# A change to a kernel

A Trainium2 kernel in Tile for eight cores. Each change is traced through the code before it is run; then its result is given, and at the end why.

## The inputs

From the reference program:

~~~python
kernel_name = 'mk_decoder_postln_d1_seqx_r8_0bf160'
~~~

The reference program's inputs, by name, type and shape, before any split over the cores:

~~~text
x: bfloat16 [8, 128, 512]
ctx_4096: bfloat16 [8, 128, 512]
mask_1x1xSxS2_ff0: bfloat16 [1, 1, 128, 128]
L0_xattn_q_proj_w: bfloat16 [4096, 512]
L0_xattn_k_proj_w: bfloat16 [1024, 512]
L0_xattn_v_proj_w: bfloat16 [1024, 512]
L0_xattn_o_proj_w: bfloat16 [512, 4096]
L0_xattn_q_norm_w: bfloat16 [128]
L0_xattn_k_norm_w: bfloat16 [128]
L0_ffn_gate_w: bfloat16 [513, 3]
L0_ffn_gate_b: bfloat16 [3]
L0_ffn_w1: bfloat16 [3, 512, 512]
L0_ffn_b1: bfloat16 [3, 512]
L0_ffn_w2: bfloat16 [3, 512, 512]
L0_ffn_b2: bfloat16 [3, 512]
~~~

## The kernel

This version passes the check below.

~~~python
import numpy as np
import ml_dtypes
import concourse.bass as bass
from concourse import mybir
from concourse.kernels.custom_comms.mesh import (
    tile_mesh_allgather_device,
    tile_mesh_alltoall_device,
)
AX = ("core_a", "core_b", "hbm")
GROUPS = [list(range(8))]
ACT = mybir.ActivationFunctionType
ALU = mybir.AluOpType
X = mybir.AxisListType.X
BF = mybir.dt.bfloat16
F32 = mybir.dt.float32
def input_shard_spec():
    return {
        "x": (None, None, AX),
        "ctx_4096": (AX, None, None),
        "L0_xattn_q_proj_w": (AX, None),
        "L0_xattn_k_proj_w": (AX, None),
        "L0_xattn_v_proj_w": (AX, None),
        "L0_xattn_o_proj_w": (None, AX),
    }
def _constants():
    i = np.arange(128)
    eye = np.eye(128)
    block = np.where((i[:, None] % 16) == (i[None, :] % 16), 0.0, -1e30)
    cb = np.concatenate([eye, 2 * eye, block], axis=1).astype(ml_dtypes.bfloat16)
    ones = np.ones((128, 128))
    row0 = np.zeros((128, 128))
    row0[0] = 1
    vis = int(128 * 0.3)
    tv = np.zeros((128, 2))
    tv[vis:, 0] = 1.0 / ((128 - vis) * 512)
    tv[:vis, 1] = 1.0 / (vis * 512)
    cf = np.concatenate([ones, row0, tv], axis=1).astype(np.float32)
    return cb, cf
def kernel(tc, ins, outs):
    nc = tc.nc
    cb_np, cf_np = _constants()
    cb_dram = nc.inline_tensor(cb_np, name="consts_bf16")
    cf_dram = nc.inline_tensor(cf_np, name="consts_f32")
    x, ctx = ins["x"], ins["ctx_4096"]
    out = outs[0]
    with (
        tc.sbuf_pool(name="once", bufs=1) as pool,
        tc.sbuf_pool(name="work", bufs=3) as work,
        tc.psum_pool(name="ps", bufs=1) as ps,
        tc.manual_schedule(
            engines={
                mybir.EngineType.PE, mybir.EngineType.Activation, mybir.EngineType.DVE, mybir.EngineType.SP,
            }
        ),
    ):
        def after(inst, point):
            tc.add_manual_dep(
                inst.ins, point.ins.name,
                mybir.DependencyInfo(mybir.DependencyClass.Sync, mybir.DependencyReason.DATA),
                reason="spread the loads",
            )
        def pst(name, tag):
            bufs = {"q": 2, "s": 2, "o": 1, "x": 1, "m": 1}[tag]
            return ps.tile([128, 512], F32, name=name, tag=tag, bufs=bufs)
        tbank = ps.tile([128, 2, 512], BF, name="tbank")
        turn = [0]
        def bft(name, tag):
            if tag == "t":
                turn[0] ^= 1
                return tbank[:, turn[0], :]
            bufs = {"q": 2, "s": 2, "o": 1, "x": 1, "m": 1}[tag]
            return ps.tile([128, 1024], BF, name=name, tag=tag, bufs=bufs)
        chain = [None]
        def pl(inst):
            if chain[0] is not None:
                tc.add_manual_dep(
                    inst.ins, chain[0].name,
                    mybir.DependencyInfo(mybir.DependencyClass.NoSync, mybir.DependencyReason.DATA),
                    reason="Pool order",
                )
            chain[0] = inst.ins
            return inst
        def send(kind, dst, src, stream):
            def go():
                if kind == "gather":
                    tile_mesh_allgather_device(
                        tc, dst, src, "R p f -> S p R f", replica_groups=GROUPS, stream=stream
                    )
                else:
                    tile_mesh_alltoall_device(tc, dst, src, replica_groups=GROUPS, stream=stream)
            if chain[0] is None:
                go()
            else:
                with tc.issue_after(chain[0]):
                    go()
            for ins in reversed(nc.cur_bb.bb.instructions):
                if isinstance(ins, mybir.InstRemoteDMABroadcastHostgenTriggerAnt):
                    chain[0] = ins
                    break
        cb = pool.tile([128, 384], BF, name="cb")
        xs = pool.tile([128, 8, 64], BF, name="xs")
        cx = pool.tile([128, 512], BF, name="cx")
        wk = pool.tile([128, 512], BF, name="wk")
        wv = pool.tile([128, 512], BF, name="wv")
        wq = pool.tile([128, 4, 512], BF, name="wq")
        wo = pool.tile([128, 4, 512], BF, name="wo")
        cf = pool.tile([128, 258], F32, name="cf")
        msk = pool.tile([128, 128], BF, name="msk")
        w1 = pool.tile([128, 3, 4, 512], BF, name="w1")
        w2 = pool.tile([128, 3, 4, 512], BF, name="w2")
        nw = pool.tile([128, 2], BF, name="nw")
        b1 = pool.tile([128, 3, 4], BF, name="b1")
        b2 = pool.tile([1, 3 * 512], BF, name="b2")
        gw = pool.tile([128, 4, 3], BF, name="gw")
        gl = pool.tile([1, 6], BF, name="gl")
        nc.sync.dma_start(out=xs[:], in_=x.rearrange("b c l -> c b l"))
        nc.scalar.dma_start(out=cb[:], in_=cb_dram[:, :])
        nc.sync.dma_start(out=cx[:], in_=ctx[0])
        nc.scalar.dma_start(out=wk[:], in_=ins["L0_xattn_k_proj_w"][:, :])
        nc.scalar.dma_start(out=wv[:], in_=ins["L0_xattn_v_proj_w"][:, :])
        nc.sync.dma_start(
            out=wq[:], in_=ins["L0_xattn_q_proj_w"].rearrange("(h d) i -> d h i", h=4)
        )
        nc.sync.dma_start(out=nw[:, 0:1], in_=ins["L0_xattn_q_norm_w"][:].unsqueeze(1))
        nc.sync.dma_start(out=nw[:, 1:2], in_=ins["L0_xattn_k_norm_w"][:].unsqueeze(1))
        nc.sync.dma_start(out=msk[:], in_=ins["mask_1x1xSxS2_ff0"][0, 0])
        def load(dst, src_ap, point):
            after(nc.sync.dma_start(out=dst, in_=src_ap), point)
        ident, ident2, block = cb[:, 0:128], cb[:, 128:256], cb[:, 256:384]
        ones_f, row0_f, tv = cf[:, 0:128], cf[:, 128:256], cf[:, 256:258]
        mhalf = pool.tile([128, 8], F32, name="mhalf")
        nc.vector.memset(mhalf[:], -0.5)
        base_e = pool.tile([128, 3], F32, name="base_e")
        nc.vector.memset(base_e[:], float(np.e))
        ones_row = pool.tile([1, 128], BF, name="ones_row")
        nc.vector.memset(ones_row[:], 1.0)
        ones_col = pool.tile([128, 1], BF, name="ones_col")
        nc.vector.memset(ones_col[:], 1.0)
        nc.scalar.preload_act_table_set("exp_and_others")
        xr = pool.tile([128, 4, 8, 16], BF, name="xr")
        nc.vector.tensor_copy(xr[:], xs[:].rearrange("c n (g l) -> c g n l", g=4))
        xrf = xr[:].rearrange("c g n l -> c g (n l)")
        def xg(g):
            return xrf[:, g, :]
        def transposes(src, name, tag):
            t = bft(name, tag)
            for k in range(4):
                nc.tensor.transpose(t[:, 128 * k : 128 * (k + 1)], src(k), ident)
            return t[:, 0:512].rearrange("p (k d) -> p k d", k=4)
        sm = pool.tile([128, 4, 128], F32, name="sm")
        nmx = pool.tile([128, 4], F32, name="nmx")
        p1 = pool.tile([128, 4, 128], BF, name="p1")
        sum1 = pool.tile([128, 4], F32, name="sum1")
        r1 = pool.tile([128, 4], F32, name="r1")
        pn1 = pool.tile([128, 4, 128], BF, name="pn1")
        pt1 = pool.tile([128, 512], BF, name="pt1")
        xt = pool.tile([128, 4, 128], BF, name="xt")
        ysend = pool.tile([128, 8, 64], BF, name="ysend")
        grs = []
        for hf in range(2):
            gr = pst(f"gr{hf}", "s")
            for g in (0, 1):
                nc.tensor.matmul(
                    gr[:, 128 * g : 128 * (g + 1)], xg(2 * hf + g), xg(2 * hf + g), start=True, stop=True
                )
            grs.append(gr)
        cxt = pool.tile([128, 4, 128], BF, name="cxt")
        cx_ps = transposes(lambda k: cx[:, 128 * k : 128 * (k + 1)], "cx_ps", "o")
        nc.scalar.copy(cxt[:], cx_ps)
        cxa = pool.tile([128, 8, 512], BF, name="cxa")
        send("gather", cxa[:], cxt[:].rearrange("p k t -> p (k t)"), "ctx")
        cxa_v = cxa[:].rearrange("p r (k t) -> p r k t", k=4)
        xt_ps = transposes(xg, "xt_ps", "t")
        for hf in range(2):
            hs = slice(2 * hf, 2 * hf + 2)
            nc.vector.scalar_tensor_tensor(
                sm[:, hs, :], grs[hf][:, 0:256].rearrange("p (g m) -> p g m", g=2),
                float(1.0 / np.sqrt(128.0)), block.unsqueeze(1).broadcast_to([128, 2, 128]),
                ALU.mult, ALU.add,
            )
            nc.vector.tensor_reduce(nmx[:, hs], sm[:, hs, :], X, ALU.max, negate=True)
            for g in (2 * hf, 2 * hf + 1):
                nc.scalar.activation(
                    p1[:, g, :], sm[:, g, :], ACT.Exp, bias=nmx[:, g : g + 1], accum_out=sum1[:, g : g + 1]
                )
        nc.vector.tensor_copy(xt[:], xt_ps)
        wkv = pool.tile([128, 4, 256], BF, name="wkv")
        wk_ps = transposes(lambda k: wk[:, 128 * k : 128 * (k + 1)], "wk_ps", "m")
        wv_ps = transposes(lambda k: wv[:, 128 * k : 128 * (k + 1)], "wv_ps", "o")
        y_pss, pt_pss = [], []
        for hf in range(2):
            y_ps = pst(f"y_ps{hf}", "q")
            nc.tensor.matmul(
                y_ps[:, 0:256], ident2, xrf[:, 2 * hf : 2 * hf + 2].rearrange("c g f -> c (g f)"),
                start=True, stop=False,
            )
            y_pss.append(y_ps)
        for hf in range(2):
            hs = slice(2 * hf, 2 * hf + 2)
            nc.vector.reciprocal(r1[:, hs], sum1[:, hs])
            for g in (2 * hf, 2 * hf + 1):
                nc.vector.tensor_scalar(pn1[:, g, :], p1[:, g, :], r1[:, g : g + 1], None, ALU.mult)
        nc.scalar.copy(wkv[:, :, 0:128], wk_ps)
        for hf in range(2):
            pt_ps = bft(f"pt_ps{hf}", "t")
            for g in (2 * hf, 2 * hf + 1):
                nc.tensor.transpose(pt_ps[:, 128 * (g % 2) : 128 * (g % 2 + 1)], pn1[:, g, :], ident)
            nc.vector.tensor_copy(pt1[:, 256 * hf : 256 * (hf + 1)], pt_ps[:, 0:256])
        for hf in range(2):
            for g in (2 * hf, 2 * hf + 1):
                gs = slice(128 * g, 128 * (g + 1))
                nc.tensor.matmul(
                    y_pss[hf][:, 128 * (g % 2) : 128 * (g % 2 + 1)], xt[:, g, :], pt1[:, gs],
                    start=False, stop=(g % 2 == 1),
                )
            y_out = ysend[:].rearrange("c n (g l) -> c g n l", g=4)[:, 2 * hf : 2 * hf + 2]
            y_in = y_pss[hf][:, 0:256].rearrange("c (g n l) -> c g n l", g=2, n=8)
            if hf:
                y_done = nc.vector.tensor_copy(y_out, y_in)
            else:
                nc.scalar.copy(y_out, y_in)
        nc.scalar.copy(wkv[:, :, 128:256], wv_ps)
        yr = pool.tile([128, 8, 64], BF, name="yr")
        send("a2a", yr[:], ysend[:], "y")
        load(wo[:], ins["L0_xattn_o_proj_w"].rearrange("(a n) j -> n a j", a=4), y_done)
        nwf = pool.tile([128, 1], F32, name="nwf")
        nc.vector.tensor_scalar(nwf[:], nw[:, 0:1], float(1.0 / np.sqrt(128.0)), None, ALU.mult)
        nc.vector.tensor_tensor(nwf[:], nwf[:], nw[:, 1:2], ALU.mult)
        wqt = pool.tile([128, 4, 4, 128], BF, name="wqt")
        for h in range(4):
            t = transposes(lambda k, h=h: wq[:, h, 128 * k : 128 * (k + 1)], f"wq_ps{h}", "t" if h % 2 else "m")
            if h % 2:
                nc.scalar.copy(wqt[:, h], t)
            else:
                nc.vector.tensor_copy(wqt[:, h], t)
        kv = pool.tile([128, 8, 256], BF, name="kv")
        ksq = pool.tile([128, 8], F32, name="ksq")
        krs = pool.tile([128, 8], F32, name="krs")
        kn = pool.tile([128, 8, 128], BF, name="kn")
        kt = pool.tile([128, 8, 128], BF, name="kt")
        def kv_proj(bp):
            kp = pst(f"kv_ps{bp}", "q" if bp < 2 else "s")
            for j in range(2):
                for k in range(4):
                    nc.tensor.matmul(
                        kp[:, 256 * j : 256 * (j + 1)], cxa_v[:, 2 * bp + j, k, :], wkv[:, k, :],
                        start=(k == 0), stop=(k == 3),
                    )
            nc.scalar.copy(kv[:, 2 * bp : 2 * bp + 2, :].rearrange("p b f -> p (b f)"), kp[:])
        def k_squares(bp):
            for b in (2 * bp, 2 * bp + 1):
                junk = work.tile([128, 128], BF, name="junk")
                nc.vector.scalar_tensor_tensor(
                    junk[:], kv[:, b, 0:128], 1.0 / 128, kv[:, b, 0:128], ALU.mult, ALU.mult,
                    accum_out=ksq[:, b : b + 1],
                )
        def k_scale(q):
            c4 = slice(4 * q, 4 * q + 4)
            nc.vector.tensor_scalar(ksq[:, c4], ksq[:, c4], 1e-5, None, ALU.add)
            pl(nc.gpsimd.tensor_tensor(krs[:, c4], ksq[:, c4], mhalf[:, 0:4], ALU.pow))
            for b in range(4 * q, 4 * q + 4):
                if b % 2:
                    nc.scalar.activation(kn[:, b, :], kv[:, b, 0:128], ACT.Copy, scale=krs[:, b : b + 1])
                else:
                    nc.vector.tensor_scalar(kn[:, b, :], kv[:, b, 0:128], krs[:, b : b + 1], None, ALU.mult)
        def k_transpose(q):
            t = bft(f"kt_ps{q}", "t")
            for j in range(4):
                nc.tensor.transpose(t[:, 128 * j : 128 * (j + 1)], kn[:, 4 * q + j, :], ident)
            nc.vector.tensor_scalar(
                kt[:, 4 * q : 4 * q + 4, :].rearrange("p b t -> p (b t)"), t[:, 0:512], nwf[:], None, ALU.mult
            )
        wot = pool.tile([128, 4, 4, 128], BF, name="wot")
        def wo_transpose(h):
            t = transposes(lambda k: wo[:, k, 128 * h : 128 * (h + 1)], f"wo_ps{h}", "o" if h % 2 else "m")
            if h % 2:
                nc.scalar.copy(wot[:, h], t)
            else:
                nc.vector.tensor_copy(wot[:, h], t)
        def stats(src, name):
            st = pool.tile([128, 6], F32, name=name + "_st")
            nc.vector.bn_stats(st[:], src)
            mv = pool.tile([128, 2], F32, name=name + "_mv")
            nc.vector.bn_aggr(mv[:], st[:])
            return mv
        def rstd(mv, name):
            ve = pool.tile([128, 1], F32, name=name + "_ve")
            rs = pool.tile([128, 1], F32, name=name + "_rs")
            nc.vector.tensor_scalar(ve[:], mv[:, 1:2], 1e-5, None, ALU.add)
            pl(nc.gpsimd.tensor_tensor(rs[:], ve[:], mhalf[:, 0:1], ALU.pow))
            return rs
        kv_proj(0)
        yrf = yr[:].rearrange("p r l -> p (r l)")
        mv1 = stats(yrf, "ln1")
        yc = pool.tile([128, 512], BF, name="yc")
        nc.vector.tensor_scalar(yc[:], yrf, mv1[:, 0:1], None, ALU.subtract)
        yt = pool.tile([128, 4, 128], BF, name="yt")
        yt_ps = transposes(lambda k: yc[:, 128 * k : 128 * (k + 1)], "yt_ps", "t")
        yt_done = nc.vector.tensor_copy(yt[:], yt_ps)
        ev1 = pool.tile([128, 1], F32, name="ev1")
        nc.vector.tensor_scalar(ev1[:], mv1[:, 1:2], 1e-5, 1e-5, ALU.add, ALU.mult)
        ya = pool.tile([128, 8, 512], BF, name="ya")
        send("gather", ya[:], yt[:].rearrange("p k t -> p (k t)"), "x1")
        ya_v = ya[:].rearrange("p r (k t) -> p r k t", k=4)
        va = pool.tile([128, 8, 1], F32, name="va")
        send("gather", va[:], ev1[:], "var")
        rs1 = rstd(mv1, "ln1")
        kv_proj(1)
        k_squares(0)
        kv_proj(2)
        k_squares(1)
        k_scale(0)
        wo_transpose(0)
        wo_transpose(1)
        kv_proj(3)
        k_transpose(0)
        wo_transpose(2)
        k_squares(2)
        wo_transpose(3)
        k_squares(3)
        k_scale(1)
        woa = []
        for h in range(4):
            w = pool.tile([128, 8, 512], BF, name=f"woa{h}")
            send("gather", w[:], wot[:, h].rearrange("p k n -> p (k n)"), f"wo{h}")
            woa.append(w)
        x1f = pool.tile([128, 512], F32, name="x1f")
        x1h = pool.tile([128, 512], BF, name="x1h")
        x1l = pool.tile([128, 512], BF, name="x1l")
        nc.vector.tensor_scalar(x1f[:], yrf, mv1[:, 0:1], rs1[:], ALU.subtract, ALU.mult)
        nc.vector.tensor_copy(x1h[:], x1f[:])
        nc.vector.tensor_tensor(x1l[:], x1f[:], x1h[:], ALU.subtract)
        xo = pst("xo", "x")
        qts, q2s, sps, rqs, pes, smes, pns, pts = {}, {}, {}, {}, {}, {}, {}, {}
        ots, oas = {}, {}
        def u_q(u):
            h, th = divmod(u, 2)
            qp = pst(f"q_ps{u}", "q")
            for k in range(4):
                nc.tensor.matmul(
                    qp[:], wqt[:, h, k, :], ya_v[:, 4 * th : 4 * th + 4, k, :], start=(k == 0), stop=(k == 3)
                )
            qt = work.tile([128, 512], BF, name="qt", bufs=4)
            q2 = work.tile([128, 512], BF, name="q2", bufs=3)
            nc.scalar.copy(qt[:], qp[:])
            pl(nc.gpsimd.tensor_tensor(q2[:], qt[:], qt[:], ALU.mult))
            qts[u], q2s[u] = qt, q2
        def u_sumsq(u):
            th = u % 2
            qs = pst(f"qs{u}", "m")
            for i in range(4):
                nc.tensor.matmul(
                    qs[:, i : i + 1], q2s[u][:, 128 * i : 128 * (i + 1)], ones_col[:], start=True, stop=True
                )
            qms = work.tile([128, 4], F32, name="qms")
            nc.vector.scalar_tensor_tensor(
                qms[:], qs[:, 0:4], 1.0 / 128, va[:, 4 * th : 4 * th + 4, 0], ALU.mult, ALU.add
            )
            rq = work.tile([128, 4], F32, name="rq")
            pl(nc.gpsimd.tensor_tensor(rq[:], qms[:], mhalf[:, 0:4], ALU.pow))
            rqs[u] = rq
        def u_scores(u):
            th = u % 2
            sp = pst(f"s_ps{u}", "s")
            for i in range(4):
                nc.tensor.matmul(
                    sp[:, 128 * i : 128 * (i + 1)], qts[u][:, 128 * i : 128 * (i + 1)], kt[:, 4 * th + i, :],
                    start=True, stop=True,
                )
            sps[u] = sp
        def u_softmax(u):
            sl = work.tile([128, 4, 128], F32, name="sl", bufs=2)
            for i in range(4):
                nc.vector.scalar_tensor_tensor(
                    sl[:, i, :], sps[u][:, 128 * i : 128 * (i + 1)], rqs[u][:, i : i + 1], msk[:],
                    ALU.mult, ALU.add,
                )
            nm = work.tile([128, 4], F32, name="nm")
            nc.vector.tensor_reduce(nm[:], sl[:], X, ALU.max, negate=True)
            pe = work.tile([128, 4, 128], BF, name="pe")
            sme = work.tile([128, 4], F32, name="sme")
            for i in range(4):
                nc.scalar.activation(
                    pe[:, i, :], sl[:, i, :], ACT.Exp, bias=nm[:, i : i + 1], accum_out=sme[:, i : i + 1]
                )
            pes[u], smes[u] = pe, sme
        def u_norm(u):
            rse = work.tile([128, 4], F32, name="rse")
            nc.vector.reciprocal(rse[:], smes[u][:])
            pn = work.tile([128, 4, 128], BF, name="pn")
            for i in range(4):
                nc.vector.tensor_scalar(pn[:, i, :], pes[u][:, i, :], rse[:, i : i + 1], None, ALU.mult)
            pns[u] = pn
        def u_transpose(u):
            tp = bft(f"p_ps{u}", "t")
            for i in range(4):
                nc.tensor.transpose(tp[:, 128 * i : 128 * (i + 1)], pns[u][:, i, :], ident)
            pt = work.tile([128, 512], BF, name="pt")
            nc.vector.tensor_copy(pt[:], tp[:, 0:512])
            pts[u] = pt
        def u_av(u):
            h, th = divmod(u, 2)
            if th == 0:
                ots[h] = pool.tile([128, 8, 128], BF, name=f"ot{h}")
            op = pst(f"o_ps{u}", "o")
            for i in range(4):
                nc.tensor.matmul(
                    op[:, 128 * i : 128 * (i + 1)], kv[:, 4 * th + i, 128:256],
                    pts[u][:, 128 * i : 128 * (i + 1)], start=True, stop=True,
                )
            done = nc.scalar.copy(
                ots[h][:, 4 * th : 4 * th + 4, :].rearrange("p b t -> p (b t)"), op[:]
            )
            if th == 1:
                oas[h] = pool.tile([128, 8, 128], BF, name=f"oa{h}")
                send("a2a", oas[h][:], ots[h][:], f"o{h}")
            return done
        def o_proj(h, lo, hi):
            for r in range(lo, hi):
                nc.tensor.matmul(
                    xo[:], oas[h][:, r, :], woa[h][:, r, :], start=False, stop=(h == 3 and r == 7)
                )
        u_q(0)
        k_transpose(1)
        u_q(1)
        nc.tensor.matmul(xo[:], ident, x1h[:], start=True, stop=False)
        nc.tensor.matmul(xo[:], ident, x1l[:], start=False, stop=False)
        u_sumsq(0)
        filler = {5: [(0, 0, 4)], 6: [(0, 4, 8)], 7: [(1, 0, 4)], 8: [(1, 4, 8)]}
        ffn_loads = {
            3: [(w1, "L0_ffn_w1", 2), (w1, "L0_ffn_w1", 0)],
            4: [(w1, "L0_ffn_w1", 1), (w2, "L0_ffn_w2", 2)],
            5: [(w2, "L0_ffn_w2", 0), (w2, "L0_ffn_w2", 1)],
        }
        for s in range(9):
            if s + 1 < 8:
                u_sumsq(s + 1)
            if s < 8:
                u_scores(s)
            if s + 2 < 8:
                u_q(s + 2)
            if s < 8:
                u_softmax(s)
            for f in filler.get(s, ()):
                o_proj(*f)
            if s >= 1:
                u_norm(s - 1)
                u_transpose(s - 1)
                done = u_av(s - 1)
                for dst, src_name, e in ffn_loads.get(s, ()):
                    load(dst[:, e], ins[src_name][e].rearrange("(k p) f -> p k f", p=128), done)
                if s == 3:
                    load(cf[:], cf_dram[:, :], done)
                    load(b1[:], ins["L0_ffn_b1"].rearrange("e (k p) -> p e k", p=128), done)
                    load(b2[:], ins["L0_ffn_b2"][:, :].flatten().unsqueeze(0), done)
                    load(gw[:], ins["L0_ffn_gate_w"][0:512, :].rearrange("(k p) e -> p k e", p=128), done)
                    load(gl[:, 0:3], ins["L0_ffn_gate_w"][512:513, :], done)
                    load(gl[:, 3:6], ins["L0_ffn_gate_b"][:].unsqueeze(0), done)
        nc.scalar.preload_act_table_set("gelu_and_others")
        o_proj(2, 0, 8)
        b1f = pool.tile([128, 3, 4], F32, name="b1f")
        nc.vector.tensor_copy(b1f[:], b1[:])
        b1h = pool.tile([128, 4], F32, name="b1h")
        nc.vector.tensor_scalar(b1h[:], b1[:, 2, :], 0.5, None, ALU.mult)
        gp = pool.tile([128, 8], F32, name="gp")
        nc.vector.memset(gp[:], -1.0)
        o_proj(3, 0, 8)
        yes = {}
        for e, tag in ((2, "s"), (0, "s"), (1, "m")):
            yes[e] = pst(f"ye_ps{e}", tag)
            nc.tensor.matmul(
                yes[e][:], ones_row[:], b2[:, 512 * e : 512 * (e + 1)], start=True, stop=False
            )
        mv2 = stats(xo[:], "ln2")
        rs2 = rstd(mv2, "ln2")
        x2b = pool.tile([128, 512], BF, name="x2b")
        x2t = pool.tile([128, 4, 128], BF, name="x2t")
        nc.vector.tensor_scalar(x2b[:], xo[:], mv2[:, 0:1], rs2[:], ALU.subtract, ALU.mult)
        x2_ps = transposes(lambda k: x2b[:, 128 * k : 128 * (k + 1)], "x2_ps", "t")
        nc.vector.tensor_copy(x2t[:], x2_ps)
        x2f = pool.tile([128, 512], F32, name="x2f")
        nc.vector.tensor_scalar(x2f[:], xo[:], mv2[:, 0:1], rs2[:], ALU.subtract, ALU.mult)
        ra = pool.tile([128, 1], F32, name="ra")
        nc.vector.tensor_reduce(ra[:], x2f[:], X, ALU.add, apply_absolute_value=True)
        tvr = pool.tile([128, 2], F32, name="tvr")
        nc.vector.tensor_scalar(tvr[:], tv, ra[:], None, ALU.mult)
        hps = {}
        def expert_in(e, tag):
            hps[e] = pst(f"h_ps{e}", tag)
            for f in range(4):
                for k in range(4):
                    nc.tensor.matmul(
                        hps[e][:, 128 * f : 128 * (f + 1)], w1[:, e, k, 128 * f : 128 * (f + 1)],
                        x2t[:, k, :], start=(k == 0), stop=(k == 3),
                    )
        ats = {e: pool.tile([128, 4, 128], BF, name=f"at{e}") for e in range(3)}
        def expert_act(e):
            for f in range(4):
                hsl = hps[e][:, 128 * f : 128 * (f + 1)]
                at = ats[e][:, f, :]
                if e == 0:
                    nc.scalar.activation(at, hsl, ACT.Tanh, bias=b1f[:, 0, f : f + 1])
                elif e == 1:
                    nc.scalar.activation(at, hsl, ACT.Gelu, bias=b1f[:, 1, f : f + 1])
                else:
                    th = work.tile([128, 128], F32, name="th")
                    nc.scalar.activation(th[:], hsl, ACT.Tanh, bias=b1h[:, f : f + 1], scale=0.5)
                    hb = work.tile([128, 128], F32, name="hb")
                    nc.vector.tensor_scalar(hb[:], hsl, b1f[:, 2, f : f + 1], 0.5, ALU.add, ALU.mult)
                    nc.vector.scalar_tensor_tensor(at, th[:], 1.0, hb[:], ALU.add, ALU.mult)
        def expert_out(e):
            for f in range(4):
                nc.tensor.matmul(yes[e][:], ats[e][:, f, :], w2[:, e, f, :], start=False, stop=(f == 3))
        expert_in(2, "q")
        rp = pst("r_ps", "o")
        for k in range(4):
            nc.tensor.matmul(rp[:, 2:5], x2t[:, k, :], gw[:, k, :], start=(k == 0), stop=(k == 3))
        nc.tensor.matmul(rp[:, 5:11], ones_row[:], gl[:], start=True, stop=True)
        nc.tensor.matmul(rp[:, 0:2], ones_f, tvr[:], start=True, stop=True)
        expert_act(2)
        expert_in(0, "q")
        expert_act(0)
        rr = pool.tile([128, 16], F32, name="rr")
        nc.vector.tensor_copy(rr[:, 0:11], rp[:, 0:11])
        ratio = pool.tile([128, 1], F32, name="ratio")
        nc.vector.tensor_scalar(ratio[:], rr[:, 1:2], 1e-8, None, ALU.add)
        nc.vector.reciprocal(ratio[:], ratio[:])
        nc.vector.tensor_tensor(ratio[:], ratio[:], rr[:, 0:1], ALU.mult)
        lg = pool.tile([128, 3], F32, name="lg")
        nc.vector.scalar_tensor_tensor(lg[:], rr[:, 5:8], ratio[:], rr[:, 8:11], ALU.mult, ALU.add)
        nc.vector.tensor_tensor(lg[:], lg[:], rr[:, 2:5], ALU.add)
        lmx = pool.tile([128, 1], F32, name="lmx")
        nc.vector.tensor_reduce(lmx[:], lg[:], X, ALU.max)
        nc.vector.tensor_scalar(lg[:], lg[:], lmx[:], None, ALU.subtract)
        pl(nc.gpsimd.tensor_tensor(gp[:, 0:3], base_e[:], lg[:], ALU.pow))
        expert_in(1, "q")
        expert_act(1)
        expert_out(2)
        gsum = pool.tile([128, 1], F32, name="gsum")
        nc.vector.tensor_reduce(gsum[:], gp[:, 0:3], X, ALU.add)
        nc.vector.reciprocal(gsum[:], gsum[:])
        nc.vector.tensor_scalar(gp[:, 0:3], gp[:, 0:3], gsum[:], None, ALU.mult)
        top = pool.tile([128, 8], F32, name="top")
        nc.vector.max(top[:], gp[:])
        p0_ps = pst("p0_ps", "o")
        nc.tensor.matmul(p0_ps[:, 0:4], row0_f, gp[:, 0:4], start=True, stop=True)
        expert_out(0)
        den = pool.tile([128, 1], F32, name="den")
        nc.vector.scalar_tensor_tensor(den[:], top[:, 0:1], 1e-8, top[:, 1:2], ALU.add, ALU.add)
        nc.vector.reciprocal(den[:], den[:])
        tw = pool.tile([128, 2], F32, name="tw")
        nc.vector.tensor_scalar(tw[:], top[:, 0:2], den[:], None, ALU.mult)
        p0 = pool.tile([128, 4], F32, name="p0")
        nc.vector.tensor_copy(p0[:], p0_ps[:, 0:4])
        cc = pool.tile([128, 3], F32, name="cc")
        nc.vector.tensor_tensor(cc[:, 0:2], p0[:, 1:3], p0[:, 0:2], ALU.is_gt)
        nc.vector.tensor_tensor(cc[:, 2:3], p0[:, 2:3], p0[:, 0:1], ALU.is_gt)
        rk = pool.tile([128, 3], F32, name="rk")
        nc.vector.tensor_tensor(rk[:, 0:1], cc[:, 0:1], cc[:, 2:3], ALU.add)
        nc.vector.scalar_tensor_tensor(rk[:, 1:2], cc[:, 1:2], 1.0, cc[:, 0:1], ALU.add, ALU.subtract)
        nc.vector.scalar_tensor_tensor(rk[:, 2:3], rk[:, 0:1], -1.0, rk[:, 1:2], ALU.mult, ALU.subtract)
        nc.vector.tensor_scalar(rk[:, 2:3], rk[:, 2:3], 3.0, None, ALU.add)
        g1 = pool.tile([128, 3], F32, name="g1")
        nc.vector.tensor_scalar(g1[:], rk[:], 0.0, tw[:, 0:1], ALU.is_equal, ALU.mult)
        g2 = pool.tile([128, 3], F32, name="g2")
        nc.vector.tensor_scalar(g2[:], rk[:], 1.0, tw[:, 1:2], ALU.is_equal, ALU.mult)
        gg = pool.tile([128, 3], F32, name="gg")
        nc.vector.tensor_tensor(gg[:], g1[:], g2[:], ALU.add)
        expert_out(1)
        acc = x2f
        for e in (2, 0, 1):
            nxt = pool.tile([128, 512], F32, name=f"acc{e}")
            nc.vector.scalar_tensor_tensor(nxt[:], yes[e][:], gg[:, e : e + 1], acc[:], ALU.mult, ALU.add)
            acc = nxt
        mv3 = stats(acc[:], "ln3")
        rs3 = rstd(mv3, "ln3")
        for hf in range(2):
            res = pool.tile([128, 256], BF, name=f"res{hf}")
            cs = slice(256 * hf, 256 * (hf + 1))
            nc.vector.tensor_scalar(res[:], acc[:, cs], mv3[:, 0:1], rs3[:], ALU.subtract, ALU.mult)
            alls = pool.tile([128, 8, 256], BF, name=f"alls{hf}")
            send("gather", alls[:], res[:], f"out{hf}")
            (nc.scalar if hf else nc.sync).dma_start(
                out=out[:, :, cs].rearrange("b c l -> c b l"), in_=alls[:]
            )
~~~

## The check

Each version is built for the chip and then run in the instruction-level simulator with its race detector on. The run must end, and the outputs must be finite and agree with the reference within bounds. A version can fail by a data race, a semaphore race, a deadlock, NaN or inf, wrong values, a read of memory that it has not written, or a refusal by the build. The simulator fills memory that was never written with NaN and refuses most reads of bytes that still belong to an earlier tile. Tile gives a tile its slot at its first write; tiles of one tag take their slots in the order in which the code first writes them, while other ready work may be reordered; a deadlock over slots is found when the kernel is built. The race detector takes semaphore waits and drains, with what follows from them, as order. Queue order serves between TensorE's matmuls and transposes, except in the row-tile case below; on another engine it does not order a compute instruction's write after an earlier compute instruction's read, whatever the distance. It also counts as data races, when nothing orders them, two engines on one PSUM bank and 32-partition quadrant, reads included; two matmuls from different row tiles of one tiling mode into one bank and quadrant; and two Pool instructions in which different Q7 cores both read or both write the same 16 partitions, the cores being counted from each operand's start partition. A wait on an engine's compute instruction covers its earlier compute instructions. Most reads of SBUF or PSUM bytes last written under another tensor's name are refused, padding included.

## Change 1, to the kernel above

~~~diff
--- before.py
+++ after.py
@@ -117,7 +117,7 @@
         nc.scalar.dma_start(out=cb[:], in_=cb_dram[:, :])
         nc.sync.dma_start(out=cx[:], in_=ctx[0])
         nc.scalar.dma_start(out=wk[:], in_=ins["L0_xattn_k_proj_w"][:, :])
-        nc.scalar.dma_start(out=wv[:], in_=ins["L0_xattn_v_proj_w"][:, :])
+        nc.sync.dma_start(out=wv[:], in_=ins["L0_xattn_v_proj_w"][:, :])
         nc.sync.dma_start(
             out=wq[:], in_=ins["L0_xattn_q_proj_w"].rearrange("(h d) i -> d h i", h=4)
         )
@@ -132,11 +132,13 @@
         nc.vector.memset(mhalf[:], -0.5)
         base_e = pool.tile([128, 3], F32, name="base_e")
         nc.vector.memset(base_e[:], float(np.e))
+        epst = pool.tile([128, 1], F32, name="epst")
+        nc.vector.memset(epst[:], 1e-5)
         ones_row = pool.tile([1, 128], BF, name="ones_row")
         nc.vector.memset(ones_row[:], 1.0)
         ones_col = pool.tile([128, 1], BF, name="ones_col")
         nc.vector.memset(ones_col[:], 1.0)
-        nc.scalar.preload_act_table_set("exp_and_others")
+        nc.scalar.preload_act_table_set("natural_log_exp_and_others")
         xr = pool.tile([128, 4, 8, 16], BF, name="xr")
         nc.vector.tensor_copy(xr[:], xs[:].rearrange("c n (g l) -> c g n l", g=4))
         xrf = xr[:].rearrange("c g n l -> c g (n l)")
@@ -186,7 +188,6 @@
         nc.vector.tensor_copy(xt[:], xt_ps)
         wkv = pool.tile([128, 4, 256], BF, name="wkv")
         wk_ps = transposes(lambda k: wk[:, 128 * k : 128 * (k + 1)], "wk_ps", "m")
-        wv_ps = transposes(lambda k: wv[:, 128 * k : 128 * (k + 1)], "wv_ps", "o")
         y_pss, pt_pss = [], []
         for hf in range(2):
             y_ps = pst(f"y_ps{hf}", "q")
@@ -219,6 +220,7 @@
                 y_done = nc.vector.tensor_copy(y_out, y_in)
             else:
                 nc.scalar.copy(y_out, y_in)
+        wv_ps = transposes(lambda k: wv[:, 128 * k : 128 * (k + 1)], "wv_ps", "o")
         nc.scalar.copy(wkv[:, :, 128:256], wv_ps)
         yr = pool.tile([128, 8, 64], BF, name="yr")
         send("a2a", yr[:], ysend[:], "y")
@@ -227,14 +229,15 @@
         nc.vector.tensor_scalar(nwf[:], nw[:, 0:1], float(1.0 / np.sqrt(128.0)), None, ALU.mult)
         nc.vector.tensor_tensor(nwf[:], nwf[:], nw[:, 1:2], ALU.mult)
         wqt = pool.tile([128, 4, 4, 128], BF, name="wqt")
-        for h in range(4):
-            t = transposes(lambda k, h=h: wq[:, h, 128 * k : 128 * (k + 1)], f"wq_ps{h}", "t" if h % 2 else "m")
+        def wq_transpose(h):
+            t = transposes(lambda k: wq[:, h, 128 * k : 128 * (k + 1)], f"wq_ps{h}", "t" if h % 2 else "m")
             if h % 2:
                 nc.scalar.copy(wqt[:, h], t)
             else:
                 nc.vector.tensor_copy(wqt[:, h], t)
         kv = pool.tile([128, 8, 256], BF, name="kv")
         ksq = pool.tile([128, 8], F32, name="ksq")
+        kln = pool.tile([128, 8], F32, name="kln")
         krs = pool.tile([128, 8], F32, name="krs")
         kn = pool.tile([128, 8, 128], BF, name="kn")
         kt = pool.tile([128, 8, 128], BF, name="kt")
@@ -256,8 +259,8 @@
                 )
         def k_scale(q):
             c4 = slice(4 * q, 4 * q + 4)
-            nc.vector.tensor_scalar(ksq[:, c4], ksq[:, c4], 1e-5, None, ALU.add)
-            pl(nc.gpsimd.tensor_tensor(krs[:, c4], ksq[:, c4], mhalf[:, 0:4], ALU.pow))
+            nc.scalar.activation(kln[:, c4], ksq[:, c4], ACT.Ln, bias=epst[:])
+            nc.scalar.activation(krs[:, c4], kln[:, c4], ACT.Exp, scale=-0.5)
             for b in range(4 * q, 4 * q + 4):
                 if b % 2:
                     nc.scalar.activation(kn[:, b, :], kv[:, b, 0:128], ACT.Copy, scale=krs[:, b : b + 1])
@@ -289,49 +292,61 @@
             nc.vector.tensor_scalar(ve[:], mv[:, 1:2], 1e-5, None, ALU.add)
             pl(nc.gpsimd.tensor_tensor(rs[:], ve[:], mhalf[:, 0:1], ALU.pow))
             return rs
+        wq_transpose(0)
+        wq_transpose(1)
         kv_proj(0)
         yrf = yr[:].rearrange("p r l -> p (r l)")
         mv1 = stats(yrf, "ln1")
         yc = pool.tile([128, 512], BF, name="yc")
         nc.vector.tensor_scalar(yc[:], yrf, mv1[:, 0:1], None, ALU.subtract)
-        yt = pool.tile([128, 4, 128], BF, name="yt")
+        yt = pool.tile([128, 514], BF, name="yt")
+        nc.vector.tensor_scalar(
+            yt[:, 512:514].bitcast(F32), mv1[:, 1:2], 1e-5, 1e-5, ALU.add, ALU.mult
+        )
         yt_ps = transposes(lambda k: yc[:, 128 * k : 128 * (k + 1)], "yt_ps", "t")
-        yt_done = nc.vector.tensor_copy(yt[:], yt_ps)
-        ev1 = pool.tile([128, 1], F32, name="ev1")
-        nc.vector.tensor_scalar(ev1[:], mv1[:, 1:2], 1e-5, 1e-5, ALU.add, ALU.mult)
-        ya = pool.tile([128, 8, 512], BF, name="ya")
-        send("gather", ya[:], yt[:].rearrange("p k t -> p (k t)"), "x1")
-        ya_v = ya[:].rearrange("p r (k t) -> p r k t", k=4)
+        nc.vector.tensor_copy(yt[:, 0:512].rearrange("p (k t) -> p k t", k=4), yt_ps)
+        ya = pool.tile([128, 8, 514], BF, name="ya")
+        send("gather", ya[:], yt[:], "x1")
+        ya_v = ya[:, :, 0:512].rearrange("p r (k t) -> p r k t", k=4)
         va = pool.tile([128, 8, 1], F32, name="va")
-        send("gather", va[:], ev1[:], "var")
-        rs1 = rstd(mv1, "ln1")
-        kv_proj(1)
-        k_squares(0)
-        kv_proj(2)
-        k_squares(1)
-        k_scale(0)
-        wo_transpose(0)
-        wo_transpose(1)
-        kv_proj(3)
-        k_transpose(0)
-        wo_transpose(2)
-        k_squares(2)
-        wo_transpose(3)
-        k_squares(3)
-        k_scale(1)
-        woa = []
-        for h in range(4):
-            w = pool.tile([128, 8, 512], BF, name=f"woa{h}")
-            send("gather", w[:], wot[:, h].rearrange("p k n -> p (k n)"), f"wo{h}")
-            woa.append(w)
+        ln1 = pool.tile([128, 1], F32, name="ln1")
+        rs1 = pool.tile([128, 1], F32, name="rs1")
+        nc.scalar.activation(ln1[:], mv1[:, 1:2], ACT.Ln, bias=epst[:])
+        nc.scalar.activation(rs1[:], ln1[:], ACT.Exp, scale=-0.5)
         x1f = pool.tile([128, 512], F32, name="x1f")
         x1h = pool.tile([128, 512], BF, name="x1h")
         x1l = pool.tile([128, 512], BF, name="x1l")
+        kv_proj(1)
+        k_squares(0)
+        wq_transpose(2)
+        k_squares(1)
+        k_scale(0)
+        kv_proj(2)
+        k_transpose(0)
+        wq_transpose(3)
+        wo_transpose(0)
+        k_squares(2)
+        kv_proj(3)
+        wo_transpose(1)
+        k_squares(3)
+        k_scale(1)
         nc.vector.tensor_scalar(x1f[:], yrf, mv1[:, 0:1], rs1[:], ALU.subtract, ALU.mult)
-        nc.vector.tensor_copy(x1h[:], x1f[:])
-        nc.vector.tensor_tensor(x1l[:], x1f[:], x1h[:], ALU.subtract)
+        pl(nc.gpsimd.tensor_copy(x1h[:], x1f[:]))
+        pl(nc.gpsimd.tensor_tensor(x1l[:], x1f[:], x1h[:], ALU.subtract))
+        wo_transpose(2)
+        wo_transpose(3)
+        k_transpose(1)
+        woa = []
+        def wo_send(hp):
+            w = pool.tile([128, 8, 1024], BF, name=f"woa{hp}")
+            send(
+                "gather", w[:], wot[:, 2 * hp : 2 * hp + 2].rearrange("p h k n -> p (h k n)"), f"wo{hp}"
+            )
+            woa.append(w[:].rearrange("p r (h j) -> p r h j", h=2))
+        wo_send(0)
+        wo_send(1)
         xo = pst("xo", "x")
-        qts, q2s, sps, rqs, pes, smes, pns, pts = {}, {}, {}, {}, {}, {}, {}, {}
+        qts, q2s, sps, rqs, pes, smes, pns, tps, pts = ({} for _ in range(9))
         ots, oas = {}, {}
         def u_q(u):
             h, th = divmod(u, 2)
@@ -340,8 +355,8 @@
                 nc.tensor.matmul(
                     qp[:], wqt[:, h, k, :], ya_v[:, 4 * th : 4 * th + 4, k, :], start=(k == 0), stop=(k == 3)
                 )
-            qt = work.tile([128, 512], BF, name="qt", bufs=4)
-            q2 = work.tile([128, 512], BF, name="q2", bufs=3)
+            qt = work.tile([128, 512], BF, name="qt", bufs=5)
+            q2 = work.tile([128, 512], BF, name="q2", bufs=4)
             nc.scalar.copy(qt[:], qp[:])
             pl(nc.gpsimd.tensor_tensor(q2[:], qt[:], qt[:], ALU.mult))
             qts[u], q2s[u] = qt, q2
@@ -352,11 +367,11 @@
                 nc.tensor.matmul(
                     qs[:, i : i + 1], q2s[u][:, 128 * i : 128 * (i + 1)], ones_col[:], start=True, stop=True
                 )
-            qms = work.tile([128, 4], F32, name="qms")
+            qms = work.tile([128, 4], F32, name="qms", bufs=4)
             nc.vector.scalar_tensor_tensor(
                 qms[:], qs[:, 0:4], 1.0 / 128, va[:, 4 * th : 4 * th + 4, 0], ALU.mult, ALU.add
             )
-            rq = work.tile([128, 4], F32, name="rq")
+            rq = work.tile([128, 4], F32, name="rq", bufs=4)
             pl(nc.gpsimd.tensor_tensor(rq[:], qms[:], mhalf[:, 0:4], ALU.pow))
             rqs[u] = rq
         def u_scores(u):
@@ -395,8 +410,10 @@
             tp = bft(f"p_ps{u}", "t")
             for i in range(4):
                 nc.tensor.transpose(tp[:, 128 * i : 128 * (i + 1)], pns[u][:, i, :], ident)
+            tps[u] = tp
+        def u_pt(u):
             pt = work.tile([128, 512], BF, name="pt")
-            nc.vector.tensor_copy(pt[:], tp[:, 0:512])
+            nc.vector.tensor_copy(pt[:], tps[u][:, 0:512])
             pts[u] = pt
         def u_av(u):
             h, th = divmod(u, 2)
@@ -418,44 +435,50 @@
         def o_proj(h, lo, hi):
             for r in range(lo, hi):
                 nc.tensor.matmul(
-                    xo[:], oas[h][:, r, :], woa[h][:, r, :], start=False, stop=(h == 3 and r == 7)
+                    xo[:], oas[h][:, r, :], woa[h // 2][:, r, h % 2, :], start=False, stop=(h == 3 and r == 7)
                 )
         u_q(0)
-        k_transpose(1)
         u_q(1)
+        nc.vector.tensor_copy(va[:], ya[:, :, 512:514].bitcast(F32))
+        u_sumsq(0)
+        u_scores(0)
+        u_q(2)
         nc.tensor.matmul(xo[:], ident, x1h[:], start=True, stop=False)
         nc.tensor.matmul(xo[:], ident, x1l[:], start=False, stop=False)
-        u_sumsq(0)
+        u_sumsq(1)
         filler = {5: [(0, 0, 4)], 6: [(0, 4, 8)], 7: [(1, 0, 4)], 8: [(1, 4, 8)]}
         ffn_loads = {
-            3: [(w1, "L0_ffn_w1", 2), (w1, "L0_ffn_w1", 0)],
-            4: [(w1, "L0_ffn_w1", 1), (w2, "L0_ffn_w2", 2)],
-            5: [(w2, "L0_ffn_w2", 0), (w2, "L0_ffn_w2", 1)],
+            2: [(w1, "L0_ffn_w1", 2), (w1, "L0_ffn_w1", 0)],
+            3: [(w1, "L0_ffn_w1", 1), (w2, "L0_ffn_w2", 2)],
+            4: [(w2, "L0_ffn_w2", 0), (w2, "L0_ffn_w2", 1)],
         }
-        for s in range(9):
+        for s in range(10):
+            if s + 2 < 8:
+                u_sumsq(s + 2)
             if s + 1 < 8:
-                u_sumsq(s + 1)
-            if s < 8:
-                u_scores(s)
-            if s + 2 < 8:
-                u_q(s + 2)
+                u_scores(s + 1)
+            if s + 3 < 8:
+                u_q(s + 3)
             if s < 8:
                 u_softmax(s)
-            for f in filler.get(s, ()):
-                o_proj(*f)
-            if s >= 1:
-                u_norm(s - 1)
-                u_transpose(s - 1)
-                done = u_av(s - 1)
-                for dst, src_name, e in ffn_loads.get(s, ()):
+            if 0 <= s - 2 < 8:
+                u_pt(s - 2)
+                done = u_av(s - 2)
+                for dst, src_name, e in ffn_loads.get(s - 2, ()):
                     load(dst[:, e], ins[src_name][e].rearrange("(k p) f -> p k f", p=128), done)
-                if s == 3:
+                if s - 2 == 2:
                     load(cf[:], cf_dram[:, :], done)
                     load(b1[:], ins["L0_ffn_b1"].rearrange("e (k p) -> p e k", p=128), done)
                     load(b2[:], ins["L0_ffn_b2"][:, :].flatten().unsqueeze(0), done)
                     load(gw[:], ins["L0_ffn_gate_w"][0:512, :].rearrange("(k p) e -> p k e", p=128), done)
                     load(gl[:, 0:3], ins["L0_ffn_gate_w"][512:513, :], done)
                     load(gl[:, 3:6], ins["L0_ffn_gate_b"][:].unsqueeze(0), done)
+            if 0 <= s - 1 < 8:
+                u_norm(s - 1)
+            for f in filler.get(s, ()):
+                o_proj(*f)
+            if 0 <= s - 1 < 8:
+                u_transpose(s - 1)
         nc.scalar.preload_act_table_set("gelu_and_others")
         o_proj(2, 0, 8)
         b1f = pool.tile([128, 3, 4], F32, name="b1f")
~~~

### Trace

1. The hunks, in the diff's order.
   - `wv` loads from `nc.sync` instead of `nc.scalar`.
   - New `epst` [128,1] F32; the preload names `natural_log_exp_and_others`.
   - `wv_ps` (tag "o") moves below the y matmuls.
   - The wq loop becomes `wq_transpose(h)`, tags "m"/"t".
   - New `kln`; `k_scale` uses ACT Ln/Exp instead of Pool pow.
   - `yt` is [128,514] and `ya` [128,8,514], with the variance in the last two bf16 columns; the "var" gather goes.
   - `ln1`, `rs1` come from ACT; `x1h`, `x1l` from Pool; the k and wo work is reordered.
   - Four `woa` gathers become two of [128,8,1024].
   - `qt` 5, `q2` 4, `qms`/`rq` 4 slots; `u_transpose` splits off `u_pt`.
   - The loop runs 10 trips with a deeper pipeline, and loads key on `s - 2`.

2. `wv` and `epst`. The SP copy of `wv` precedes `transposes(... wv ...)`. Tile orders the two through the `wv` tile. `nc.vector.memset(epst[:], 1e-5)` precedes every Ln with `bias=epst[:]`. Closed.

3. Tag "o" has one slot. First writes run `cx_ps`, `wv_ps`, `wo_ps1`, `wo_ps3`, `o_ps0`. PE meets `wv_ps` after the y matmuls, which need `pt1` and `xt` from DVE. Its slot waits on `nc.scalar.copy(cxt[:], cx_ps)`, early on ACT. On ACT, `nc.scalar.copy(wkv[:, :, 128:256], wv_ps)` still follows the y copy. No cycle.

4. Could `kv_proj` read `wkv` before its v half is written? `kv_proj(0)` comes after both `wkv` copies in the text. Closed.

5. Tag "m" has one slot: `wk_ps`, `wq_ps0`, `wq_ps2`, `wo_ps0`, `wo_ps2`, then `qs0` onward. Each is read out before the next first write. Tag "s": `gr0`, `gr1`, `kv_ps2`, `kv_ps3`, then scores. Tag "q": `y_ps0`, `y_ps1`, `kv_ps0`, `kv_ps1`, then `q_ps`. With x 1 and `tbank` (2×512×2 = 2048 bytes), the banks are 2+2+1+1+1+1 = 8.

6. `k_scale(0)` reads `ksq[:, 0:4]`, written by `k_squares(0)` and `(1)`, which read kv of batches 0 to 3 from `kv_proj(0)` and `(1)`. For q = 1 the same holds with `k_squares(2)`, `(3)` after `kv_proj(2)`, `(3)`. The removed eps add is now the Ln bias, so krs = exp(-0.5·ln(ksq+1e-5)), the old power. The ACT-to-ACT read of `kln` needs a semaphore, which Tile generates. The Trainium skill (ScalarE) puts exp and ln together in the preloaded set and measures exp within 165 ULP, far below bf16 rounding. Closed.

7. The packed tail. Columns 512:514 start at byte 1024, a multiple of 4. In `ya` the row step is 514×2 = 1028 bytes = 257 fp32 words, so each `ya[:, r, 512:514]` begins at 1028r+1024, also 4-aligned. For r = 7 it ends at 8224 = 8×1028, inside the tile. `ya[:, :, 512:514].bitcast(F32)` gives [128,8,1], the shape of `va`. `yt` is fully written before its send: 0:512 by the copy, the rest by the `tensor_scalar`. No padding column is left unwritten.

8. Does moving fp32 bits as bf16 spoil them? The gather moves bf16 to bf16 without a cast. The low half of an fp32 word can match a bf16 NaN or inf pattern, about one in 256 for arbitrary mantissas. Every computing instruction reads those bytes as F32. What remains is whether the simulator inspects DMA payloads for finiteness under the DMA's dtype; no printed line tells, so a residual risk stands.

9. `va` order: DVE writes it after `u_q(1)` and before `u_sumsq(0)`, whose `qms` instruction first reads it. `ya_v` slices columns 0:512 only, and k·128+t keeps its meaning. Closed.

10. `x1h` and `x1l` on Pool: all operands are SBUF, so the ban on PSUM is respected. `x1l` reads what `x1h` wrote in the same partitions, hence the same Q7 core. `x1f` needs `rs1`, issued on ACT before `kv_proj(1)`'s copy. Pool's chain is x1 send, `x1h`, `x1l`, wo0, wo1, `q2` of unit 0. `x1f` on DVE follows `k_scale(1)`, which needs only ctx data and weights, so no earlier DVE work waits on the later sends.

11. `woa`: `wot[:, 2hp:2hp+2]` flattened as (h k n) puts head h at 512·(h%2). `woa[h // 2][:, r, h % 2, :]` picks it. `wot[3]` is written by `wo_transpose(3)` before `wo_send(1)`. Correct; 2×16384 bytes equal the old 4×8192.

12. Prologue and trip s = 0: `u_q(0..2)`, `u_sumsq(0..1)` and `u_scores(0)` are done; then `u_sumsq(2)`, `u_scores(1)`, `u_q(3)`, softmax(0). Live `q_ps` values are drained by ACT at once. `kt` halves come from `k_transpose(0)` and `(1)`, both earlier.

13. Trip s = 4: `u_sumsq(6)`, `u_scores(5)` into the slot of scores 3, released by softmax(3) in trip 3. `u_q(7)` writes `qt` in unit 2's slot, last read by scores(2) in trip 1. `q2` unit 7 takes unit 3's slot, read in trip 1. `rq` unit 6 takes unit 2's slot, read by softmax(2) in trip 2. Each slot was freed by earlier text.

14. Then `u_pt(2)`, `u_av(2)`, `u_norm(3)`, `u_transpose(3)`. Could `tps[2]` be overwritten before `u_pt(2)`? It was written in trip 3, and no other tag "t" user comes between. The two `tbank` halves share one bank, so DVE's read and PE's next write must not overlap; the skill's PSUM page counts any two engines on a bank and quadrant. Both go through the single tensor `tbank`, and Tile serialises same-bank pairs within a tensor. Closed.

15. Cycle check in trip s: PE's `u_av(s-2)` waits on DVE `u_pt(s-2)`, behind softmax(s) on DVE. Softmax(s) needs scores(s) from the previous trip and `rq[s]`. That Pool pow sits in the chain behind sends of earlier trips only. `u_transpose(s-1)` needs `u_norm(s-1)`, which needs exps of the previous trip. No edge points forward.

16. Last trips: s = 8 does `u_pt(6)`, `u_av(6)`, `u_norm(7)`, `u_transpose(7)`; s = 9 does `u_pt(7)`, `u_av(7)`, sending `o3`. `o_proj(2, ...)` and `o_proj(3, ...)` follow the loop. Fillers at 5 and 7 use `oas[0]`, sent at s = 3, and `oas[1]`, sent at s = 5. Loads fire at s = 4, 5, 6, all before the FFN reads.

17. `yt_done` is removed and no remaining line names it. SBUF grows by about 2 KiB (`qt` and `q2` one slot each), small beside about 190 KiB of listed tiles against the 208 KiB usable.

18. No ordering, slot or indexing fault was found. The riskiest new access is the fp32 variance carried in bf16 columns: alignment and first writes close, and `nc.vector.tensor_copy(va[:], ya[:, :, 512:514].bitcast(F32))` restores the type before any arithmetic. What stays open is a finiteness check on the DMA payload, and behind it the mesh helper's treatment of a 514-column row. The forecast is a pass.

Verdict before the run: it passes the check (chance of passing: 75 in 100).

### Result

The version produced NaN or inf.

~~~text
concourse.bass_interp.WorkerFailure: Worker process crashed during simulation: 7 (exit code 1)
Worker 7 raised bass_rust.NonfiniteError: yt_269 has 1 nan elements, 0.0015199416342412452%
~~~

## Trying a fix

Step 8 leaves this fault open: fp32 bits sent under a bf16 dtype. The percentage for `yt_269` on worker 7 is one element in 65792 = 128 × 514, likely a low half of a variance word. The packed row must travel as F32, in `yt` and `ya` alike.

~~~diff
--- before.py
+++ after.py
@@ -300,13 +300,15 @@
         yc = pool.tile([128, 512], BF, name="yc")
         nc.vector.tensor_scalar(yc[:], yrf, mv1[:, 0:1], None, ALU.subtract)
-        yt = pool.tile([128, 514], BF, name="yt")
+        yt = pool.tile([128, 257], F32, name="yt")
         nc.vector.tensor_scalar(
-            yt[:, 512:514].bitcast(F32), mv1[:, 1:2], 1e-5, 1e-5, ALU.add, ALU.mult
+            yt[:, 256:257], mv1[:, 1:2], 1e-5, 1e-5, ALU.add, ALU.mult
         )
         yt_ps = transposes(lambda k: yc[:, 128 * k : 128 * (k + 1)], "yt_ps", "t")
-        nc.vector.tensor_copy(yt[:, 0:512].rearrange("p (k t) -> p k t", k=4), yt_ps)
-        ya = pool.tile([128, 8, 514], BF, name="ya")
+        nc.vector.tensor_copy(
+            yt[:, 0:256].bitcast(BF).rearrange("p (k t) -> p k t", k=4), yt_ps
+        )
+        ya = pool.tile([128, 8, 257], F32, name="ya")
         send("gather", ya[:], yt[:], "x1")
-        ya_v = ya[:, :, 0:512].rearrange("p r (k t) -> p r k t", k=4)
+        ya_v = ya[:, :, 0:256].bitcast(BF).rearrange("p r (k t) -> p r k t", k=4)
         va = pool.tile([128, 8, 1], F32, name="va")
         ln1 = pool.tile([128, 1], F32, name="ln1")
@@ -440,5 +442,5 @@
         u_q(0)
         u_q(1)
-        nc.vector.tensor_copy(va[:], ya[:, :, 512:514].bitcast(F32))
+        nc.vector.tensor_copy(va[:], ya[:, :, 256:257])
         u_sumsq(0)
         u_scores(0)
~~~

As F32, the variance is an ordinary finite word, and a pair of finite bf16 values is finite too, because its upper half supplies the exponent. The row stays 1028 bytes and the single gather stays. The new risk is `bitcast(BF)` widening a sliced F32 view before `rearrange`; the failing version built only the opposite direction. A later race that the NaN hid is also possible. Both weigh less than the fault closed. Chance of passing: 82 in 100.

The patched version passed the check.

The run confirms that F32 `yt` and `ya` end the stop and that both `bitcast(BF)` views build and agree with the reference; no chip ran it. The bytes sent are the same, so the patch relabels them and only quiets the check. It gives up nothing of the change. "The packed row must travel as F32" is too strong: a separate F32 gather of `ev1`, as before the change, also avoids the pattern.

## Why change 1 failed

The deciding rule comes from the message's share: finiteness was judged in bfloat16, the dtype both of the tile and of the gather's operand. The message names no column, but the patch changes no byte of the row and passes with values that agree with the reference, so the NaN was only a bfloat16 reading of the low half of one finite variance word. Before the change the variance had its own float32 tile `ev1` and its own "var" gather.

On a chip only the checker objects: the gather has no dtype change, so the bytes travel unchanged, and `ya[:, :, 512:514].bitcast(F32)` would restore the float32 number before any arithmetic (not run).

The trace in hindsight. Step 8 asked the right question and then let it go. It put the match at "about one in 256 for arbitrary mantissas" and called what remained "a residual risk", without multiplying by the number of words. One core packs 128 of them and eight cores 1,024, so about four NaN or inf patterns are to be expected, and a run with none has a chance near two percent if the low bits are arbitrary. The only open matter was therefore whether the check looks at `yt` in its own dtype. `send("gather", ya[:], yt[:], "x1")` shows a bfloat16 operand spanning columns 512 and 513. "Every computing instruction reads those bytes as F32" did not cover that send.

Step 18 then leaned on the later bitcast, saying that it "restores the type before any arithmetic", which comes after the gather has already named the bytes as bfloat16. It also left the 514-column row open; the patched version passed with a row of the same 1028 bytes, as 257 float32 words, and no second fault showed.

To carry over. When float32 bits are packed into bfloat16 columns and sent under the bfloat16 type, count the words over all cores against the share of half-words that read as NaN or inf. If the expected count is not far below one, this checker's finiteness test will likely stop the run, even though the bytes would arrive intact.
